# Layer norm, causal attention with null key, expert-choice routed feed-forward

A Trainium2 kernel in Tile, and a series of changes to it. Each change is traced through the code, then its result is given.

A loop over head pairs runs causal attention one pair per trip: `te` forms scores in PSUM, `ve` reduces them against a bias tile, `se` takes the exponentials, and earlier pairs' probabilities are transposed and multiplied with the values. Norms, projections and router logits of neighbouring sequences fill the same trips, and bias tiles masked in the first `HP` pairs are kept in the DRAM tile `causal` for all later sequences. Afterwards a bitwise threshold search picks each expert's tokens, which are gathered from `table` and passed through two layers built from seven-product block multiplications. Semaphores and slots are generated from the tracked accesses to tiles, and the `Pinned` wrappers hold the instructions of an engine in program order.

## The inputs

The reference program's inputs, by name, type and shape:

~~~text
x: float32 [16, 512, 512]
fside_16xSxS_0: float32 [16, 512, 512]
cond_64: float32 [16, 64]
mask_BxS_bk0: bool [16, 512]
L0_cond_g_in: float32 [512]
L0_cond_null_attn_bias: float32 [16]
L0_cond_Wq: float32 [512, 1024]
L0_cond_Wkv: float32 [512, 128]
L0_cond_Wo: float32 [1024, 512]
L0_cond_g_out: float32 [512]
L0_ffn_norm_weight: float32 [512]
L0_ffn_router_weight: float32 [16, 512]
L0_ffn_router_bias: float32 [16]
L0_ffn_fc1_weight: float32 [16, 2048, 512]
L0_ffn_fc1_bias: float32 [16, 2048]
L0_ffn_fc2_weight: float32 [16, 512, 2048]
L0_ffn_fc2_bias: float32 [16, 512]
~~~

## The kernel

This version passes the check below. Parts that the changes do not touch are left out, as marked.

~~~python
from contextlib import ExitStack
import concourse.bass as bass
import concourse.tile as tile
from concourse import mybir
from concourse.masks import make_identity
from concourse._compat import with_exitstack
F32 = mybir.dt.float32
BF16 = mybir.dt.bfloat16
F16 = mybir.dt.float16
I32 = mybir.dt.int32
U8 = mybir.dt.uint8
AF = mybir.ActivationFunctionType
ALU = mybir.AluOpType
AX = mybir.AxisListType
PSUM = bass.MemoryType.PSUM
DRAM = bass.MemoryType.DRAM
P = 128
EPS = 1e-5
BIG = float(2.0**100)
@with_exitstack
def tile_adaln_ffn(
    ctx: ExitStack,
# ... lines 23 to 41 left out
):
    nc = tc.nc
    B, N, D = x.shape
    H = 2 * bias.shape[0]
    DH = null_kv.shape[1]
    E, _, F = fc1.shape
    NT = B * N
    TT = NT // P
    CAP = NT // E
    DC = D // P
    FC = F // P
    QB = N // P
    HP = H // 2
    NC = P // E
    CR = TT // NC
    G = CAP // P
# ... lines 58 to 61 left out
    SW = off[-1] + ext[-1]
    PB = 3 * (QB - 1) + QB
    toff = [sum(QB - k for k in range(kb)) for kb in range(QB)]
    TB = SW // P
    SQ = 32
    SN = P // SQ
    x_t = x.rearrange("b n d -> (b n) d")
    out_t = out.rearrange("b n d -> (b n) d")
    dram = ctx.enter_context(tc.tile_pool(name="dram", bufs=1, space=DRAM))
    table = dram.tile([NT, D], F32, name="table")
    gtab = dram.tile([NT, E], F32, name="gtab")
    ctab = dram.tile([E * TT, P], F32, name="ctab")
    causal = dram.tile([HP, P, 2, SW], F32, name="causal")
    keep = ctx.enter_context(tc.tile_pool(name="keep", bufs=1))
    ident = keep.tile([P, P], F32, name="ident")
    make_identity(nc, ident)
    lt = keep.tile([P, E, TT], F32, name="lt")
    ones = keep.tile([P, P], F32, name="ones")
    nc.vector.memset(ones, 1.0)
    same = keep.tile([P, P], F32, name="same")
# ... lines 82 to 90 left out
    ahead_of = keep.tile([P, P], F32, name="ahead_of")
    nc.gpsimd.affine_select(
        out=ahead_of, in_=same, pattern=[[1, P]], compare_op=ALU.is_ge, fill=0.0,
        base=-1, channel_multiplier=-1,
    )
    same16 = keep.tile([P, P], F16, name="same16")
    nc.vector.tensor_copy(same16, same)
    ahead16 = keep.tile([P, P], F16, name="ahead16")
    nc.vector.tensor_copy(ahead16, ahead_of)
    bits = keep.tile([P, 31], I32, name="bits")
    for k in range(31):
        nc.vector.memset(bits[:, k : k + 1], 1 << k)
    class Pinned:
        def __init__(self, engine):
            self.engine = engine
        def __getattr__(self, name):
            made = getattr(self.engine, name)
            return lambda *args, **kwargs: tc.keep_in_program_order(made(*args, **kwargs))
    te, ve, se, ge = [Pinned(a) for a in (nc.tensor, nc.vector, nc.scalar, nc.gpsimd)]
    with ExitStack() as st:
        const = st.enter_context(tc.tile_pool(name="const", bufs=1))
        work = st.enter_context(tc.tile_pool(name="work", bufs=2))
        xnp = st.enter_context(tc.tile_pool(name="xnp", bufs=QB))
        small = st.enter_context(tc.tile_pool(name="small", bufs=4))
        seq = st.enter_context(tc.tile_pool(name="seq", bufs=2))
        biasp = st.enter_context(tc.tile_pool(name="biasp", bufs=2))
        probs = st.enter_context(tc.tile_pool(name="probs", bufs=2))
        probd = st.enter_context(tc.tile_pool(name="probd", bufs=1))
        probt = st.enter_context(tc.tile_pool(name="probt", bufs=2))
        qap = st.enter_context(tc.tile_pool(name="qap", bufs=2))
        outp = st.enter_context(tc.tile_pool(name="outp", bufs=2 * HP - 2))
        ps_s = st.enter_context(tc.tile_pool(name="ps_s", bufs=4, space=PSUM))
        ps_t = st.enter_context(tc.tile_pool(name="ps_t", bufs=1, space=PSUM))
        ps_m = st.enter_context(tc.tile_pool(name="ps_m", bufs=3, space=PSUM))
        wkv_c = wkv.rearrange("(c p) n -> p c n", p=P)
        wvk_sb = const.tile([P, DC, 2 * DH], F32, name="wvk_sb")
        g_in_sb = const.tile([P, DC], F32, name="g_in_sb")
        wq_sb = const.tile([P, DC, H * DH], F32, name="wq_sb")
        nb_sb = const.tile([P, H], F32, name="nb_sb")
        nn_sb = const.tile([P, H], F32, name="nn_sb")
        vk_col = const.tile([P, 1], F32, name="vk_col")
        nv_col = const.tile([P, 1], F32, name="nv_col")
        wo_sb = const.tile([P, HP, D], F32, name="wo_sb")
        g_out_sb = const.tile([P, D], F32, name="g_out_sb")
        nw_sb = const.tile([P, D], F32, name="nw_sb")
        rw_sb = const.tile([P, DC, E], F32, name="rw_sb")
        rb_sb = const.tile([P, E], F32, name="rb_sb")
        nc.scalar.dma_start(out=g_in_sb, in_=g_in)
        for j in range(2):
            nc.scalar.dma_start(
                out=wvk_sb[:, :, j * DH : (j + 1) * DH], in_=wkv_c[:, :, (1 - j) * DH : (2 - j) * DH]
            )
            nc.scalar.dma_start(
                out=vk_col[j * DH : (j + 1) * DH, :],
                in_=null_kv[1 - j].rearrange("(d o) -> d o", o=1),
            )
        for c in range(DC):
            nc.scalar.dma_start(out=wq_sb[:, c, :], in_=wq[c * P : (c + 1) * P, :])
        nc.scalar.dma_start(out=nb_sb, in_=null_bias.partition_broadcast(P))
        for j in range(2):
            nc.scalar.dma_start(
                out=nv_col[j * DH : (j + 1) * DH, :], in_=null_kv[1].rearrange("(d o) -> d o", o=1)
            )
        nc.scalar.dma_start(out=wo_sb, in_=wo.rearrange("(c p) n -> p c n", p=P))
        nc.scalar.dma_start(out=g_out_sb, in_=g_out.partition_broadcast(P))
        nc.scalar.dma_start(out=nw_sb, in_=norm_w.partition_broadcast(P))
        nc.scalar.dma_start(out=rw_sb, in_=router_w.rearrange("(c p) e -> p c e", p=P))
        nc.scalar.dma_start(out=rb_sb, in_=router_b.partition_broadcast(P))
        mhalf = const.tile([P, 1], F32, name="mhalf")
        nc.vector.memset(mhalf, -0.5)
        one_sb = const.tile([P, P], BF16, name="one_sb")
        nc.vector.memset(one_sb, 0.0)
        for j in range(2):
            nc.vector.memset(one_sb[j * DH : j * DH + 1, :], 1.0)
        kms = []
        for i in range(2):
            km = const.tile([P, N], BF16, name=f"km{i}")
            nc.vector.memset(km, 0.0)
            kms.append(km)
        class Norm:
            def __init__(self, tag):
                self.tag = tag
            def column(self, name, n=1):
                return small.tile([P, n], F32, name=f"{self.tag}_{name}", tag=f"{self.tag}_{name}")
            def inv_sqrt(self, src, mul):
                t = self.column("t")
                ve.tensor_scalar(t, src, mul, EPS, ALU.mult, ALU.add)
                r = self.column("r")
                ge.tensor_tensor(r, t, mhalf, ALU.pow)
                return r
            def measure(self, src):
                self.src = src
                s6 = self.column("s6", nc.vector.BN_STATS_DIM)
                ve.bn_stats(s6, src)
                self.mv = self.column("mv", nc.vector.BN_AGGR_DIM)
                ve.bn_aggr(self.mv, s6)
                self.r = self.inv_sqrt(self.mv[:, 1:2], 1.0)
            def apply(self, dst):
                ve.tensor_scalar(dst, self.src, self.mv[:, 0:1], self.r, ALU.subtract, ALU.mult)
        def load_bias(p):
            bt = biasp.tile([P, 2, SW], F32, name=f"bias_{p}", tag="bias")
            if p >= HP:
                nc.sync.dma_start(out=bt, in_=causal[p % HP])
                return bt
            nc.sync.dma_start(out=bt, in_=bias[p])
            for q in range(QB):
                diag = bt[:, :, off[q] + ext[q] - P : off[q] + ext[q]]
                ge.affine_select(
                    out=diag, in_=diag, pattern=[[0, 2], [-1, P]],
                    compare_op=ALU.is_ge, fill=-BIG, base=0, channel_multiplier=1,
                )
            nc.sync.dma_start(out=causal[p], in_=bt)
            return bt
        class Sequence:
            def __init__(self, b):
                self.b = b
                self.xts, self.xns, self.ots, self.xfs, self.zs, self.zps = {}, {}, [], {}, {}, {}
            def load(self, t):
                b = self.b
                rows = slice(b * N + t * P, b * N + (t + 1) * P)
                xt = work.tile([P, D], F32, name=f"x_{b}_{t}", tag="x")
                nc.sync.dma_start(out=xt, in_=x_t[rows, :])
                nc.sync.dma_start(out=out_t[rows, :], in_=xt)
                self.xts[t] = xt
            def turn(self, t):
                if t == 0:
                    self.xnt = seq.tile([P, DC, N], F32, name=f"xnt_{self.b}", tag="xnt")
                tp = ps_t.tile([P, DC, P], F32, name=f"xtp_{self.b}_{t}", tag="t")
                for c in range(DC):
                    te.transpose(tp[:, c, :], self.xns[t][:, c * P : (c + 1) * P], ident)
                ve.tensor_tensor(
                    self.xnt[:, :, t * P : (t + 1) * P], tp,
                    g_in_sb.unsqueeze(2).to_broadcast([P, DC, P]), ALU.mult,
                )
            def mask(self):
                m8 = small.tile([DH + 1, N], U8, name=f"m8_{self.b}", tag="m8", bufs=1)
                self.km = kms[self.b % 2]
                for r in (0, DH):
                    nc.sync.dma_start(out=m8[r : r + 1, :], in_=mask[self.b : self.b + 1, :])
                for r in (0, DH):
                    ve.tensor_scalar(
                        self.km[r : r + 1, :], m8[r : r + 1, :], BIG, -BIG, ALU.mult, ALU.add
                    )
            def keys_values(self, i):
                if i == 0:
                    self.ka = seq.tile([P, N], F32, name=f"ka_{self.b}", tag="ka")
                    self.vt = seq.tile([DH, N], F32, name=f"vt_{self.b}", tag="vt")
                toks = slice(i * N // 2, (i + 1) * N // 2)
                kp = ps_m.tile([P, N // 2], F32, name=f"kp_{self.b}_{i}", tag="m")
                for c in range(DC):
                    te.matmul(
                        kp, wvk_sb[:, c, :], self.xnt[:, c, toks], start=(c == 0), stop=(c == DC - 1)
                    )
                se.activation(self.ka[DH:, toks], kp[DH:, :], AF.Identity, bias=vk_col[DH:, :])
                ve.tensor_scalar(self.vt[:, toks], kp[:DH, :], vk_col[:DH, :], None, ALU.add)
                nc.sync.dma_start(out=self.ka[:DH, toks], in_=self.ka[DH:, toks])
            def turn_values(self):
                tp = ps_t.tile([P, QB, DH], F32, name=f"vtp_{self.b}", tag="t")
                for t in range(QB):
                    te.transpose(tp[:, t, :], self.vt[:, t * P : (t + 1) * P], ident[:DH, :DH])
                self.vp = seq.tile([P, QB, DH], F32, name=f"vp_{self.b}", tag="vp")
                se.copy(self.vp, tp)
            def project(self, t, i):
                b = self.b
                if i == 0:
                    self.zs[t] = work.tile([P, D], F32, name=f"z_{b}_{t}", tag="z")
                cols = slice(i * D // 2, (i + 1) * D // 2)
                op = ps_m.tile([P, D // 2], F32, name=f"op_{b}_{t}_{i}", tag="m")
                for c in range(HP):
                    te.matmul(
                        op, self.ots[c][:, t * P : (t + 1) * P], wo_sb[:, c, cols],
# ... lines 262 to 266 left out
            def project_part(self, t, cs):
                b = self.b
                op = ps_m.tile([P, D], F32, name=f"opp_{b}_{t}_{cs[0]}", tag="m")
                for c in cs:
                    te.matmul(
                        op, self.ots[c][:, t * P : (t + 1) * P], wo_sb[:, c, :],
                        start=(c == cs[0]), stop=(c == cs[-1]),
                    )
                if cs[0] == 0:
                    self.zps[t] = xnp.tile([P, D], F32, name=f"zp_{b}_{t}", tag="xn")
                    se.copy(self.zps[t], op)
                else:
                    self.zs[t] = self.zps[t]
                    ve.tensor_tensor(self.zs[t], op, self.zps[t], ALU.add)
            def turn_router(self, t):
                b = self.b
                xf = self.xfs.pop(t)
                self.rp = ps_m.tile([P, DC, P], F32, name=f"xfp_{b}_{t}", tag="m")
                for c in range(DC):
                    te.transpose(self.rp[:, c, :], xf[:, c * P : (c + 1) * P], ident)
                self.xft = work.tile([P, DC, P], F32, name=f"xft_{b}_{t}", tag="xft")
                se.copy(self.xft, self.rp)
            def logits(self, t):
                lp = self.rp[:, 0, :E]
                for c in range(DC):
                    te.matmul(
                        lp, self.xft[:, c, :], rw_sb[:, c, :], start=(c == 0), stop=(c == DC - 1)
                    )
                ve.tensor_tensor(lt[:, :, self.b * QB + t], lp, rb_sb, ALU.add)
        class InNorm:
            def __init__(self, sq, t):
                self.sq, self.t, self.norm = sq, t, Norm("ln")
            def a(self):
                self.norm.measure(self.sq.xts.pop(self.t))
            def b(self):
                xn = xnp.tile([P, D], F32, name=f"xn_{self.sq.b}_{self.t}", tag="xn")
                self.norm.apply(xn)
                self.sq.xns[self.t] = xn
            def c(self):
                pass
            d = root = c
        class OutNorm:
            def __init__(self, sq, t):
                self.sq, self.t, self.norm = sq, t, Norm("lo")
            def a(self):
                self.z = self.sq.zs.pop(self.t)
                self.norm.measure(self.z)
            def b(self, tail=False):
                self.norm.apply(self.z)
                (ve if tail else ge).tensor_tensor(self.z, self.z, g_out_sb, ALU.mult)
            def c(self):
                sq, t = self.sq, self.t
                self.xf = work.tile([P, D], F32, name=f"xf_{sq.b}_{t}", tag="xf")
                self.ss = small.tile([P, 1], F32, name=f"ss_{sq.b}_{t}", tag="ss")
                se.activation(self.xf, self.z, AF.Square, accum_out=self.ss)
            def root(self):
                self.rr = Norm("rms").inv_sqrt(self.ss, 1.0 / D)
            def d(self):
                sq, t = self.sq, self.t
                ve.scalar_tensor_tensor(self.xf, self.z, self.rr, nw_sb, ALU.mult, ALU.mult)
                row = sq.b * N + t * P
                nc.sync.dma_start(out=table[row : row + P, :], in_=self.xf)
                sq.xfs[t] = self.xf
        class Pair:
            def __init__(self, sq, hp):
                self.sq, self.hp = sq, hp
                self.name = f"{sq.b}_{hp}"
                self.sps = {}
            def queries(self):
                qp = ps_m.tile([P, N], F32, name=f"qp_{self.name}", tag="m")
                for c in range(DC):
                    te.matmul(
                        qp, wq_sb[:, c, self.hp * P : (self.hp + 1) * P], self.sq.xnt[:, c, :],
                        start=(c == 0), stop=(c == DC - 1),
                    )
                    if c == DC // 2 - 1:
                        yield
                self.qa = qap.tile([P, N], F32, name=f"qa_{self.name}", tag="qa")
                se.activation(self.qa, qp, AF.Copy, scale=scale)
            def scores(self, *blocks):
                sq = self.sq
                sps = [
                    ps_s.tile([P, N], F32, name=f"sp_{self.name}_{j}_{blocks[0]}", tag="s")
# ... lines 350 to 367 left out
            def reduce(self, q, bias_t):
                if q == QB - 1:
                    self.pt = probs.tile([P, 2, PB, P], F32, name=f"p_{self.name}", tag="p")
                    self.nm = small.tile([P, 2, QB], F32, name=f"nm_{self.name}", tag="nm")
                    self.sm = small.tile([P, 2, QB], F32, name=f"sm_{self.name}", tag="sm")
                def blocks(a):
                    return a.rearrange("p (k c) -> p k c", c=P)
                for j in range(2):
# ... lines 376 to 381 left out
                    )
            def row(self, j, q):
                return self.pt[:, j, q : q + 3 * q + 1 : 3, :]
            def exps(self, q):
                for j in range(2):
                    cols = self.row(j, q)
                    se.activation(
                        cols, cols, AF.Exp, bias=self.nm[:, j, q : q + 1], scale=-1.0,
                        accum_out=self.sm[:, j, q : q + 1],
                    )
            def sums(self):
                hp = self.hp
                ne = small.tile([P, 2, QB], F32, name=f"ne_{self.name}", tag="ne")
# ... lines 395 to 400 left out
                self.rs = small.tile([P, 2, QB], F32, name=f"rs_{self.name}", tag="rs")
# ... lines 402 to 410 left out
            def turn(self):
                self.squares = probd.tile([P, SN, 2, TB, SQ], F32, name=f"sq_{self.name}", tag="sq")
                for at, to, n in ((0, 0, 7), (8, 7, 2), (12, 9, 1)):
                    for j in range(2):
                        ve.transpose(
                            self.squares[:, :, j, to : to + n, :].rearrange("p b n i -> p n b i"),
                            self.pt[:, j, at : at + n, :].rearrange("p n (b i) -> p n b i", i=SQ),
                        )
                self.ptt = probt.tile([P, SN, 2, TB, SQ], F32, name=f"pt_{self.name}", tag="pt")
            def move(self, engine, some):
                for i in some:
                    a, b = divmod(i, SN)
                    engine.dma_start(
                        out=self.ptt[b * SQ : (b + 1) * SQ, a],
                        in_=self.squares[a * SQ : (a + 1) * SQ, b],
                    )
            def turn_last(self):
                self.ptt = probt.tile([P, SN, 2, TB, SQ], F32, name=f"pt_{self.name}", tag="pt")
                for j in range(2):
                    for i, kbs in enumerate(((0,), (1,), (2, 3))):
                        todo = [(kb, q) for kb in kbs for q in range(kb, QB)]
                        pool, tag = ((ps_t, "t"), (ps_s, "s"))[i % 2]
                        tp = pool.tile([P, len(todo), P], F32, name=f"tp_{j}_{i}", tag=tag)
# ... lines 434 to 442 left out
            def attend(self):
                ap = ps_m.tile([P, N], F32, name=f"ap_{self.name}", tag="m")
                for kb in range(QB):
                    for j in range(2):
                        te.matmul(
                            ap[j * DH : (j + 1) * DH, kb * P :], self.sq.vp[:, kb, :],
                            self.ptt[:, :, j, toff[kb] : toff[kb] + QB - kb, :].rearrange(
                                "p a n i -> p n a i"
                            ),
                            start=(kb == 0), stop=(kb == QB - 1),
                        )
                ot = outp.tile([P, N], F32, name=f"ot_{self.name}", tag="ot")
                se.activation(ot, ap, AF.Identity, bias=nv_col)
                self.sq.ots.append(ot)
        def steps(*parts):
            for part in parts:
                if hasattr(part, "__next__"):
                    yield from part
                else:
                    part()
                yield
        def some(todo, n=None):
            while n is None or n > 0:
                if next(todo, todo) is todo:
                    return
                n = None if n is None else n - 1
# ... lines 469 to 472 left out
        for b in range(B):
# ... lines 474 to 485 left out
            if b + 1 <= end:
                ts, ks, v = ((0, 1, 2, 3), (2, 4), 5) if b else ((1, 2, 3, 4), (3, 5), 6)
                for t, k in enumerate(ts):
                    first.setdefault(at + k, []).append(lambda b=b, t=t: seqs[b + 1].turn(t))
                for i, k in enumerate(ks):
                    first.setdefault(at + k, []).append(lambda b=b, i=i: seqs[b + 1].keys_values(i))
                first.setdefault(at + v, []).append(lambda b=b: seqs[b + 1].turn_values())
                first.setdefault(at + 4, []).append(lambda b=b: seqs[b + 1].mask())
            if b + 2 <= end:
                for t, k in enumerate((1, 2, 4, 7) if b else (4, 5, 6, 7)):
                    ins[at + k] = [(b + 2, t)]
        ins[0], ins[1] = [(1, 0), (1, 1)], [(1, 2), (1, 3)]
        for p, tiles in ins.items():
            loads.setdefault(max(p - 2, -1), []).extend(tiles)
        for t in range(QB):
            seqs[0].load(t)
        biases = {0: load_bias(0)}
        ve.tensor_scalar_mul(vk_col, vk_col, -1.0)
        ve.tensor_scalar_mul(nn_sb, nb_sb, -1.0)
        seqs[0].mask()
        for pair in ((0, 1), (2, 3)):
            begun = [InNorm(seqs[0], t) for t in pair]
            for n in begun:
                n.a()
            for n in begun:
                n.b()
        for t in range(QB):
            seqs[0].turn(t)
        for i in range(2):
            seqs[0].keys_values(i)
        seqs[0].turn_values()
        ahead = Pair(seqs[0], 0)
        some(ahead.queries())
        for b, t in loads.get(-1, ()):
            seqs[b].load(t)
        now, behind, turned, late = None, None, None, ()
        for p in range(B * HP + 1):
            b, hp = divmod(p, HP)
            now, ahead = ahead, None
            if p + 1 < B * HP:
                biases[p + 1] = load_bias(p + 1)
                ahead = Pair(seqs[(p + 1) // HP], (p + 1) % HP)
            for c, t in loads.get(p, ()):
                seqs[c].load(t)
# ... lines 530 to 535 left out
            if now:
                now.scores(3)
                now.scores(2, 0)
                now.reduce(3, bt)
                now.exps(3)
                now.reduce(2, bt)
                now.reduce(0, bt)
                now.exps(2)
                now.exps(0)
            for n in late:
                n.root()
            if now and behind:
                behind.turn()
                behind.move(nc.sync, range(6, SN * SN))
                behind.move(ge, range(6))
            for n in late:
                n.d()
            some(asked, 1)
            if now:
                now.scores(1)
            else:
                behind.turn_last()
            some(asked)
            if now:
                now.reduce(1, bt)
                now.exps(1)
            some(second, 1)
            if p in routes:
                seqs[routes[p][0]].turn_router(routes[p][1])
            for n in chains:
                n.a()
# ... lines 567 to 580 left out
            if p in routes:
                seqs[routes[p][0]].logits(routes[p][1])
            some(second)
            for n in chains:
                n.c()
            late = chains
            for t in {HP - 2: (0,), HP - 1: (1,), HP: (2, 3)}.get(p - end * HP, ()):
                seqs[end].project_part(t, range(early))
            if not now:
                behind.attend()
            turned, behind = behind, now
        last = seqs[end]
        ve, se, ge = nc.vector, nc.scalar, nc.gpsimd
        for t in range(QB):
            last.project_part(t, range(early, HP))
            n = OutNorm(last, t)
            n.a()
            n.b(tail=True)
            n.c()
            n.root()
            n.d()
        for t in range(QB):
            last.turn_router(t)
            last.logits(t)
    wp1 = ctx.enter_context(tc.tile_pool(name="wp1", bufs=4))
    wp2 = ctx.enter_context(tc.tile_pool(name="wp2", bufs=4))
    w2t = ctx.enter_context(tc.tile_pool(name="w2t", bufs=1))
    rt = ctx.enter_context(tc.tile_pool(name="rt", bufs=1))
    FQ = 4
    FW = F // 2 // FQ
    def weights(e):
        w1, w2 = [], []
        for i in range(FQ):
            w = wp1.tile([P, DC, 2, FW], F32, name=f"w1_{e}_{i}", tag="w1")
# ... lines 615 to 620 left out
        for i in range(FQ):
            w = wp2.tile([P, 2, FW // P, D], F32, name=f"w2_{e}_{i}", tag="w2")
# ... lines 623 to 629 left out
    blk = rt.tile([P, E, G], F32, name="blk")
    ridx = rt.tile([P, E, G], I32, name="ridx")
    slot = rt.tile([P, G], F32, name="slot")
    nc.gpsimd.iota(slot, pattern=[[P, G]], base=0, channel_multiplier=1,
                   allow_small_or_imprecise_dtypes=True)
    e64 = rt.tile([P, E, G], F32, name="e64")
    nc.gpsimd.iota(e64, pattern=[[TT, E], [0, G]], base=0, channel_multiplier=0,
                   allow_small_or_imprecise_dtypes=True)
    b1_sb = rt.tile([P, E, FC], F32, name="b1_sb")
    nc.sync.dma_start(out=b1_sb, in_=fc1_b.rearrange("p (e c) -> p e c", e=E))
    sel = w2t.tile([P, CR, P], F32, name="sel", tag="t2")
    gate = w2t.tile([P, E, TT], F32, name="gate", tag="t3")
    first = weights(0)
    xg_p = ctx.enter_context(tc.tile_pool(name="xg_p", bufs=1))
    sp = ctx.enter_context(tc.tile_pool(name="sp", bufs=2))
    hid = ctx.enter_context(tc.tile_pool(name="hid", bufs=FC // 2))
    yp = ctx.enter_context(tc.tile_pool(name="yp", bufs=3))
    te, ve, ge = [Pinned(a) for a in (nc.tensor, nc.vector, nc.gpsimd)]
    def find(e):
        cg = sp.tile([P, G, P], F32, name=f"cg_{e}", tag="cg", bufs=1)
        for g in range(G):
            ge.indirect_dma_start(
                out=cg[:, g, :], out_offset=None, in_=ctab[:, :],
                in_offset=bass.IndirectOffsetOnAxis(ap=ridx[:, e, g : g + 1], axis=0),
            )
        return cg
    def locate(e, cg):
        ve.tensor_tensor(cg, cg, slot.unsqueeze(2).to_broadcast([P, G, P]), ALU.is_le)
        wi = sp.tile([P, G], F32, name=f"wi_{e}", tag="wi")
        ve.tensor_reduce(wi, cg, AX.X, ALU.add)
        tok = sp.tile([P, G], I32, name=f"tok_{e}", tag="tok", bufs=3)
        ve.scalar_tensor_tensor(tok, blk[:, e, :], float(P), wi, ALU.mult, ALU.add)
        return tok
    def fetch(e, tok):
        xg = xg_p.tile([P, G, D], F32, name=f"xg_{e}", tag="xg")
        for g in range(G):
            ge.indirect_dma_start(
                out=xg[:, g, :], out_offset=None, in_=table[:, :],
                in_offset=bass.IndirectOffsetOnAxis(ap=tok[:, g : g + 1], axis=0),
            )
        return xg
    HC, HD, HT = FC // 2, DC // 2, CAP // 2
    def weight_sums(e, i, w):
        a = [[w[:, k * HD : (k + 1) * HD, h] for k in range(2)] for h in range(2)]
        t = wp1.tile([P, 3, HD, FW], F32, name=f"ws_{e}_{i}", tag="ws", bufs=3)
        s1, (s2, s3, s4) = a[1][0], [t[:, n] for n in range(3)]
        return (a, (s1, s2, s3, s4)), [
            lambda: ve.tensor_tensor(s3, a[0][0], a[1][0], ALU.subtract),
            lambda: ve.tensor_tensor(s1, a[1][0], a[1][1], ALU.add),
            lambda: ve.tensor_tensor(s2, s1, a[0][0], ALU.subtract),
            lambda: ve.tensor_tensor(s4, a[0][1], s2, ALU.subtract),
        ]
    def each(todo):
        for part in todo:
            part()
    with ExitStack() as st:
        big = st.enter_context(tc.tile_pool(name="big", bufs=1))
        sm = st.enter_context(tc.tile_pool(name="sm", bufs=2))
        ps_c = st.enter_context(tc.tile_pool(name="ps_c", bufs=2, space=PSUM))
        ps_w = st.enter_context(tc.tile_pool(name="ps_w", bufs=2, space=PSUM))
        CN = CR * P
        l2 = big.tile([P, CR, P], F32, name="l2")
        lt_v = lt.rearrange("p e (c r) -> p (e c) r", r=CR)
        for i in range(CR // 4):
            tp = ps_w.tile([P, 4, P], F32, name=f"ltp_{i}", tag="w")
# ... lines 695 to 701 left out
        def count(flags, than, op, red):
            nc.vector.tensor_scalar(flags, l2, than, None, op, ALU.add, accum_out=red)
        gt = sel.rearrange("p r i -> p (r i)")
        cand = None
        for k in range(31, -1, -1):
            red = sm.tile([P, 1], F16, name=f"red_{k}", tag="red")
            count(gt, 0.0 if cand is None else cand.bitcast(F32), ALU.is_ge, red)
            cnt = ps_c.tile([P, 1], F32, name=f"cnt_{k}", tag="cnt")
            nc.tensor.matmul(cnt, same16, red, start=True, stop=True)
            nxt = sm.tile([P, 1], I32, name=f"cand_{k}", tag="cand", bufs=3)
# ... lines 712 to 714 left out
            else:
                if k > 0:
                    up = sm.tile([P, 1], I32, name=f"up_{k}", tag="up")
# ... lines 718 to 720 left out
                back = sm.tile([P, 1], I32, name=f"back_{k}", tag="back")
# ... lines 722 to 727 left out
        eq = big.tile([P, CN], F32, name="eq")
        red2 = sm.tile([P, 2], F16, name="red2")
        count(gt, thr, ALU.is_gt, red2[:, 0:1])
        count(eq, thr, ALU.is_equal, red2[:, 1:2])
        offp = ps_c.tile([P, 3], F32, name="offp", tag="offp", bufs=1)
        nc.tensor.matmul(offp[:, 0:2], ahead16, red2, start=True, stop=True)
        nc.tensor.matmul(offp[:, 2:3], same16, red2[:, 0:1], start=True, stop=True)
        offs = sm.tile([P, 2], F32, name="offs")
        nc.vector.tensor_copy(offs, offp[:, 0:2])
        room = sm.tile([P, 1], F32, name="room")
# ... lines 738 to 741 left out
        s_eq = big.tile([P, CN], F32, name="s_eq")
        ve.tensor_tensor_scan(s_eq, one_v, eq, 0.0, ALU.mult, ALU.add)
        upto = big.tile([P, CR, P], F32, name="upto")
# ... lines 745 to 751 left out
        def tile_ends(es):
# ... lines 753 to 758 left out
            ends = ps_w.tile([P, n, TT], F32, name=f"ends_{es.start}", tag="w")
# ... lines 760 to 764 left out
        def slot_tiles(e, ends):
            flags = hid.tile([P, G, TT], F32, name=f"flags_{e}", tag="h")
            ve.tensor_tensor(
                flags, ends.unsqueeze(1).to_broadcast([P, G, TT]),
                slot.unsqueeze(2).to_broadcast([P, G, TT]), ALU.is_le,
            )
            ve.tensor_reduce(blk[:, e, :], flags, AX.X, ALU.add)
            ve.tensor_tensor(ridx[:, e, :], blk[:, e, :], e64[:, e, :], ALU.add)
# ... lines 773 to 775 left out
        for es in (slice(1, E // 2), slice(E // 2, E)):
            ends = tile_ends(es)
            kept = yp.tile([P, es.stop - es.start, TT], F32, name=f"kept_{es.start}", tag="y")
# ... lines 779 to 792 left out
    xe_p = ctx.enter_context(tc.tile_pool(name="xe_p", bufs=1))
    up = ctx.enter_context(tc.tile_pool(name="up", bufs=1))
    hsp = ctx.enter_context(tc.tile_pool(name="hsp", bufs=FC // 4))
    ps_x = ctx.enter_context(tc.tile_pool(name="ps_x", bufs=1, space=PSUM))
    ps_a = ctx.enter_context(tc.tile_pool(name="ps_a", bufs=2, space=PSUM))
    ps_r = ctx.enter_context(tc.tile_pool(name="ps_r", bufs=3, space=PSUM))
    def other_slot_tiles(i):
        es, kept = groups[i]
        for g in range(G):
            flags = sp.tile([P, es.stop - es.start, TT], F32, name=f"flags_{i}_{g}", tag="cg", bufs=1)
            ve.tensor_scalar(flags, kept, slot[:, g : g + 1], None, ALU.is_le)
            ve.tensor_reduce(blk[:, es, g], flags, AX.X, ALU.add)
        ve.tensor_tensor(ridx[:, es, :], blk[:, es, :], e64[:, es, :], ALU.add)
    def over_e(a):
        return a.unsqueeze(1).to_broadcast([P, E, TT])
    def shares():
        top = sp.tile([P, TT], F32, name="top", bufs=1)
# ... lines 810 to 814 left out
        for i in range(CR // 4):
            tp = ps_x.tile([P, 4, P], F32, name=f"selp_{i}", tag="x")
# ... lines 817 to 821 left out
        gs = sp.tile([P, TT], F32, name="gs", bufs=1)
        ve.tensor_reduce(gs, gate.rearrange("p e t -> p t e"), AX.X, ALU.add)
        none = sp.tile([P, TT], F32, name="none", bufs=1)
# ... lines 825 to 827 left out
        share = w2t.tile([P, TT, E], F32, name="share", tag="t4")
# ... lines 829 to 831 left out
    class Expert:
        def __init__(self, e, ws):
            self.e = e
            self.w1, self.w2 = ws
            self.sums, self.hs, self.hsums = {}, {}, {}
        def load_b2(self):
            self.b2 = sp.tile([P, D], F32, name=f"b2_{self.e}", tag="b2", bufs=1)
            nc.sync.dma_start(out=self.b2, in_=fc2_b[self.e].partition_broadcast(P))
        def turn(self, g):
            if g == 0:
                self.xe = xe_p.tile([P, DC, CAP], F32, name=f"xe_{self.e}", tag="xe")
            tp = ps_x.tile([P, DC, P], F32, name=f"xgp_{self.e}_{g}", tag="x")
            for c in range(DC):
                te.transpose(tp[:, c, :], self.xg[:, g, c * P : (c + 1) * P], ident)
            dst = self.xe[:, :, g * P : (g + 1) * P]
            if self.e == 0 and g % 2 == 1:
                nc.scalar.copy(dst, tp)
            else:
                ve.tensor_copy(dst, tp)
        def slot_sums(self):
            b = [[self.xe[:, i * HD : (i + 1) * HD, j * HT : (j + 1) * HT] for j in range(2)]
                 for i in range(2)]
            t = xe_p.tile([P, 3, HD, HT], F32, name=f"xt_{self.e}", tag="xt")
# ... lines 855 to 858 left out
            ve.tensor_tensor(t4, b[1][0], t2, ALU.subtract)
            self.b, self.t = b, (t1, t2, t3, t4)
        def weight_sums(self, i):
            self.sums[i], todo = weight_sums(self.e, i, self.w1[i])
            return todo
        def first_layer(self, m, beside):
            a, (s1, s2, s3, s4) = self.sums[m]
            b, (t1, t2, t3, t4) = self.b, self.t
            name = f"{self.e}_{m}"
            def product(out, w, x, start=True):
                for r in range(2):
                    for c in range(HD):
                        te.matmul(
                            out[:, r, :], w[:, c, r * P : (r + 1) * P], x[:, c, :],
                            start=start and r == c == 0, stop=(c == HD - 1),
                            skip_group_check=not start or r > 0,
                        )
            def bank(pool, tag, of):
                return pool.tile([P, 2, HT], F32, name=f"{of}_{name}", tag=tag)
            def gelu(a, h, r):
                f = h * HC + 2 * m + r
                nc.scalar.activation(a[0], a[1], AF.Gelu, bias=b1_sb[:, self.e, f : f + 1])
            each(beside[0])
            pa, pb, pc = bank(ps_a, "pa", "pa"), bank(ps_r, "r", "pb"), bank(ps_a, "pc", "pc")
            product(pa, a[0][0], b[0][0])
            product(pb, s2, t2)
            u2 = up.tile([P, 2, HT], F32, name=f"u2_{name}", tag="u2")
            nc.scalar.copy(u2, pa)
            ve.tensor_tensor(u2, u2, pb, ALU.add)
            each(beside[1])
            product(pc, s1, t1)
            pd = bank(ps_r, "r", "pd")
            product(pd, s3, t3)
            u3 = up.tile([P, 2, HT], F32, name=f"u3_{name}", tag="u3")
            ve.tensor_tensor(u3, u2, pd, ALU.add)
            low, high = self.hs[m] = [
                hid.tile([P, 2, CAP], F32, name=f"h_{self.e}_{h}_{m}", tag="h") for h in range(2)
            ]
            left, right = slice(0, HT), slice(HT, CAP)
            ve.tensor_tensor(high[:, :, right], u3, pc, ALU.add)
            each(beside[2])
            pe = bank(ps_r, "r", "pe")
            product(pe, a[1][1], t4)
            ve.tensor_tensor(high[:, :, left], u3, pe, ALU.add)
            each(beside[3])
            product(pa, a[0][1], b[1][0], start=False)
            product(pc, s4, b[1][1], start=False)
            ve.tensor_tensor(low[:, :, right], u2, pc, ALU.add)
            for r in range(2):
                gelu((high[:, r, :], high[:, r, :]), 1, r)
            for r in range(2):
                gelu((low[:, r, left], pa[:, r, :]), 0, r)
            for r in range(2):
                gelu((low[:, r, right], low[:, r, right]), 0, r)
        def hidden_sums(self, m):
            low, high = self.hs[m]
            a = [[h[:, :, j * HT : (j + 1) * HT] for h in (low, high)] for j in range(2)]
            t = hsp.tile([P, 3, 2, HT], F32, name=f"hs_{self.e}_{m}", tag="hs")
            s1, (s2, s3, s4) = a[1][0], [t[:, i] for i in range(3)]
            self.hsums[m] = a, (s1, s2, s3, s4)
            return [
                lambda: ve.tensor_tensor(s3, a[0][0], a[1][0], ALU.subtract),
                lambda: ve.tensor_tensor(s1, a[1][0], a[1][1], ALU.add),
                lambda: ve.tensor_tensor(s2, s1, a[0][0], ALU.subtract),
                lambda: ve.tensor_tensor(s4, a[0][1], s2, ALU.subtract),
            ]
        def second_sums(self, m):
            w = self.w2[m]
            b = [[w[:, h, :, j * D // 2 : (j + 1) * D // 2] for j in range(2)] for h in range(2)]
            if m == 0:
                self.t2 = [
                    w2t.tile([P, FQ, FW // P, D // 2], F32, name=f"w2t_{self.e}_{i}", tag=f"t{i}")
                    for i in (2, 3, 4)
                ]
                self.bs = {}
            t1, (t2, t3, t4) = b[0][1], [t[:, m] for t in self.t2]
            self.bs[m] = b, (t1, t2, t3, t4)
            return [
                lambda: ve.tensor_tensor(t3, b[1][1], b[0][1], ALU.subtract),
                lambda: ve.tensor_tensor(t1, b[0][1], b[0][0], ALU.subtract),
                lambda: ve.tensor_tensor(t2, b[1][1], t1, ALU.subtract),
                lambda: ve.tensor_tensor(t4, b[1][0], t2, ALU.subtract),
            ]
        def second_layer(self, i, beside):
# ... lines 943 to 956 left out
            def bank(pool, tag):
                return pool.tile([P, D // 2], F32, name=f"{tag}_y_{name}_{done}", tag=tag)
# ... lines 959 to 971 left out
            u2 = up.tile([P, D // 2], F32, name=f"u2_y_{name}", tag="u2")
# ... lines 973 to 977 left out
            u3 = up.tile([P, D // 2], F32, name=f"u3_y_{name}", tag="u3")
            ve.tensor_tensor(u3, u2, pd, ALU.add)
            y1 = yp.tile([P, D], F32, name=f"y1_{name}", tag="y")
# ... lines 981 to 986 left out
            y0 = yp.tile([P, D], F32, name=f"y0_{name}", tag="y")
# ... lines 988 to 998 left out
    cgs, toks = {1: find(1)}, {}
    def some_share():
        next(share)
    for e in range(E):
# ... lines 1003 to 1006 left out
        def place(n):
            if n < E:
                toks[n] = locate(n, cgs.pop(n))
        def next_tokens():
            if nxt:
                nxt.tok = toks.pop(e + 1)
                nxt.xg = fetch(e + 1, nxt.tok)
        def gates():
            now.gg = sp.tile([P, G, E], F32, name=f"gg_{e}", tag="gg")
            for g in range(G):
                ge.indirect_dma_start(
                    out=now.gg[:, g, :], out_offset=None, in_=gtab[:, :],
                    in_offset=bass.IndirectOffsetOnAxis(ap=now.tok[:, g : g + 1], axis=0),
                )
        if e == 0:
            now.first_layer(0, ([some_share], [], [some_share], []))
            hs = now.hidden_sums(0)
            now.first_layer(1, (now.weight_sums(3), [some_share], hs[:2], hs[2:]))
            gates()
            t = [now.second_sums(m) for m in range(FQ)]
            hs = now.hidden_sums(1)
            now.first_layer(2, (t[0][:3], [lambda: place(1)] + t[1][:1], t[1][1:3] + hs[:1], hs[1:3]))
            next_tokens()
            h2 = now.hidden_sums(2)
            now.first_layer(3, (hs[3:] + t[2][:2], t[2][2:3] + t[3][:3], h2[:2], h2[2:]))
            late = [part[3] for part in t]
        else:
            gates()
            next_tokens()
            t, t1 = now.second_sums(0), now.second_sums(1)
            now.first_layer(0, ([], t, t1[:2], t1[2:]))
            hs = now.hidden_sums(0)
            now.first_layer(1, (now.weight_sums(3), hs[:2], hs[2:3], hs[3:]))
            for m in range(2, FQ):
                t, hs = now.second_sums(m), now.hidden_sums(m - 1)
                now.first_layer(m, (t[:2], t[2:] + hs[:2], hs[2:3], hs[3:]))
            late = []
        each(now.hidden_sums(FQ - 1) + late)
        besides = [{}, {}]
        def beside(i, n, part, *args):
            besides[i].setdefault(n, []).append(lambda: part(*args))
        def find_late():
            if e + 2 < E:
                cgs[e + 2] = find(e + 2)
# ... lines 1051 to 1064 left out
def kernel(**inputs):
# ... lines 1066 to 1068 left out
    def a(name):
        return np.asarray(inputs[name])
    E, F, D = a("L0_ffn_fc1_weight").shape
# ... lines 1072 to 1097 left out
    for name, value in given:
        value = np.ascontiguousarray(value)
        arrays[f"in_{name}_dram"] = value
        args.append(
            nc.dram_tensor(
# ... lines 1103 to 1105 left out
    args.append(
        nc.dram_tensor("out_0_dram", a("x").shape, mybir.dt.float32, kind="ExternalOutput").ap()
# ... lines 1108 to 1113 left out
~~~

## The check

Each version is built for the chip and then run in the instruction-level simulator with its race detector on. The run must end, and the outputs must be finite and agree with the reference within bounds. A version can fail by a data race (a PSUM bank conflict among them), a semaphore race, a deadlock, NaN or inf, wrong values, a read of memory that it has not written, or a refusal by the build. The simulator fills memory that was never written with NaN and refuses most reads of bytes that still belong to an earlier tile. Tile gives a tile its slot at its first write; tiles of one tag take their slots in the order in which the code first writes them, while other ready work may be reordered; a deadlock over slots is found when the kernel is built.

## Change 1, to the kernel above

~~~diff
--- before.py
+++ after.py
@@ -140,7 +140,12 @@
             nc.scalar.dma_start(
                 out=wvk_sb[:, :, j * DH : (j + 1) * DH], in_=wkv_c[:, :, (1 - j) * DH : (2 - j) * DH]
             )
-            nc.scalar.dma_start(
+        nc.scalar.dma_start(out=g_in_sb, in_=g_in)
+        wq_c = wq.rearrange("(c p) n -> p c n", p=P)
+        for cols in (slice(0, 2 * P), slice(2 * P, H * DH)):
+            nc.scalar.dma_start(out=wq_sb[:, :, cols], in_=wq_c[:, :, cols])
+        for j in range(2):
+            nc.gpsimd.dma_start(
                 out=vk_col[j * DH : (j + 1) * DH, :],
                 in_=null_kv[1 - j].rearrange("(d o) -> d o", o=1),
             )
~~~

The change groups the `wvk_sb` loads together, adds a second `g_in_sb` load and two column-sliced `wq_sb` loads, and moves the `vk_col` loads to the GpSimd queue. Two things are to be checked: whether `wq_sb` and `g_in_sb`, with their existing loads still in place, hold the right values at every read, and whether `vk_col` has fully landed before its in-place negation.

The kept loop writes `wq_sb[:, c, :]` from rows c * P to (c + 1) * P of `wq`. The view `wq_c` is `"(c p) n -> p c n"`, so its element (p, c, n) is row c * P + p, column n, which is the same element. The slices 0 to 2 * P and 2 * P to H * DH cover every column once. Both `g_in_sb` loads take `g_in`. Each byte is therefore written twice with one value, the second write is a tracked access ordered behind the first, and the reads in `queries` and `turn` stand after both writes in the code and depend on them.

The two `vk_col` loads fill partitions 0 to DH - 1 and DH to 2 * DH - 1. The next access is `ve.tensor_scalar_mul(vk_col, vk_col, -1.0)`, which reads all of them and so depends on both DMAs. The Trainium skill, "DMA: Bandwidth & Descriptors", says that only the full count of 16 means the data has landed, and the generated waits ask for that on any queue. The negation runs once, before `keys_values` reads the column.

Verdict: it passes the check.

Result: the version passed the check.

## Change 2, on top of change 1

~~~diff
--- before.py
+++ after.py
@@ -135,7 +135,10 @@
         nw_sb = const.tile([P, D], F32, name="nw_sb")
         rw_sb = const.tile([P, DC, E], F32, name="rw_sb")
         rb_sb = const.tile([P, E], F32, name="rb_sb")
-        nc.scalar.dma_start(out=g_in_sb, in_=g_in)
+        x0 = {}
+        for t in range(QB):
+            x0[t] = work.tile([P, D], F32, name=f"x_0_{t}", tag="x" if t < 2 else "xf")
+            nc.sync.dma_start(out=x0[t], in_=x_t[t * P : (t + 1) * P, :])
         for j in range(2):
             nc.scalar.dma_start(
                 out=wvk_sb[:, :, j * DH : (j + 1) * DH], in_=wkv_c[:, :, (1 - j) * DH : (2 - j) * DH]
@@ -149,18 +152,17 @@
                 out=vk_col[j * DH : (j + 1) * DH, :],
                 in_=null_kv[1 - j].rearrange("(d o) -> d o", o=1),
             )
-        for c in range(DC):
-            nc.scalar.dma_start(out=wq_sb[:, c, :], in_=wq[c * P : (c + 1) * P, :])
-        nc.scalar.dma_start(out=nb_sb, in_=null_bias.partition_broadcast(P))
+        nc.gpsimd.dma_start(out=nb_sb, in_=null_bias.partition_broadcast(P))
         for j in range(2):
-            nc.scalar.dma_start(
+            nc.gpsimd.dma_start(
                 out=nv_col[j * DH : (j + 1) * DH, :], in_=null_kv[1].rearrange("(d o) -> d o", o=1)
             )
-        nc.scalar.dma_start(out=wo_sb, in_=wo.rearrange("(c p) n -> p c n", p=P))
-        nc.scalar.dma_start(out=g_out_sb, in_=g_out.partition_broadcast(P))
-        nc.scalar.dma_start(out=nw_sb, in_=norm_w.partition_broadcast(P))
-        nc.scalar.dma_start(out=rw_sb, in_=router_w.rearrange("(c p) e -> p c e", p=P))
-        nc.scalar.dma_start(out=rb_sb, in_=router_b.partition_broadcast(P))
+        def later_weights():
+            ge.dma_start(out=wo_sb, in_=wo.rearrange("(c p) n -> p c n", p=P))
+            ge.dma_start(out=g_out_sb, in_=g_out.partition_broadcast(P))
+            ge.dma_start(out=nw_sb, in_=norm_w.partition_broadcast(P))
+            ge.dma_start(out=rw_sb, in_=router_w.rearrange("(c p) e -> p c e", p=P))
+            ge.dma_start(out=rb_sb, in_=router_b.partition_broadcast(P))
         mhalf = const.tile([P, 1], F32, name="mhalf")
         nc.vector.memset(mhalf, -0.5)
         one_sb = const.tile([P, P], BF16, name="one_sb")
@@ -194,18 +196,16 @@
                 ve.tensor_scalar(dst, self.src, self.mv[:, 0:1], self.r, ALU.subtract, ALU.mult)
         def load_bias(p):
             bt = biasp.tile([P, 2, SW], F32, name=f"bias_{p}", tag="bias")
-            if p >= HP:
-                nc.sync.dma_start(out=bt, in_=causal[p % HP])
-                return bt
-            nc.sync.dma_start(out=bt, in_=bias[p])
+            nc.sync.dma_start(out=bt, in_=causal[p % HP] if p >= HP else bias[p])
+            return bt
+        def mask_bias(p, bt):
             for q in range(QB):
                 diag = bt[:, :, off[q] + ext[q] - P : off[q] + ext[q]]
                 ge.affine_select(
                     out=diag, in_=diag, pattern=[[0, 2], [-1, P]],
                     compare_op=ALU.is_ge, fill=-BIG, base=0, channel_multiplier=1,
                 )
-            nc.sync.dma_start(out=causal[p], in_=bt)
-            return bt
+            ge.dma_start(out=causal[p], in_=bt)
         class Sequence:
             def __init__(self, b):
                 self.b = b
@@ -220,13 +220,19 @@
             def turn(self, t):
                 if t == 0:
                     self.xnt = seq.tile([P, DC, N], F32, name=f"xnt_{self.b}", tag="xnt")
-                tp = ps_t.tile([P, DC, P], F32, name=f"xtp_{self.b}_{t}", tag="t")
+                odd = self.b == 0 and t % 2 == 1
+                pool, tag = (ps_m, "m") if odd else (ps_t, "t")
+                tp = pool.tile([P, DC, P], F32, name=f"xtp_{self.b}_{t}", tag=tag)
                 for c in range(DC):
                     te.transpose(tp[:, c, :], self.xns[t][:, c * P : (c + 1) * P], ident)
-                ve.tensor_tensor(
-                    self.xnt[:, :, t * P : (t + 1) * P], tp,
-                    g_in_sb.unsqueeze(2).to_broadcast([P, DC, P]), ALU.mult,
-                )
+                dst = self.xnt[:, :, t * P : (t + 1) * P]
+                if odd:
+                    for c in range(DC):
+                        se.activation(dst[:, c, :], tp[:, c, :], AF.Copy, scale=g_in_sb[:, c : c + 1])
+                else:
+                    ve.tensor_tensor(
+                        dst, tp, g_in_sb.unsqueeze(2).to_broadcast([P, DC, P]), ALU.mult
+                    )
             def mask(self):
                 m8 = small.tile([DH + 1, N], U8, name=f"m8_{self.b}", tag="m8", bufs=1)
                 self.km = kms[self.b % 2]
@@ -502,20 +508,20 @@
         ins[0], ins[1] = [(1, 0), (1, 1)], [(1, 2), (1, 3)]
         for p, tiles in ins.items():
             loads.setdefault(max(p - 2, -1), []).extend(tiles)
-        for t in range(QB):
-            seqs[0].load(t)
+        seqs[0].xts = x0
         biases = {0: load_bias(0)}
-        ve.tensor_scalar_mul(vk_col, vk_col, -1.0)
-        ve.tensor_scalar_mul(nn_sb, nb_sb, -1.0)
-        seqs[0].mask()
         for pair in ((0, 1), (2, 3)):
             begun = [InNorm(seqs[0], t) for t in pair]
             for n in begun:
                 n.a()
             for n in begun:
                 n.b()
+        mask_bias(0, biases[0])
+        ve.tensor_scalar_mul(vk_col, vk_col, -1.0)
         for t in range(QB):
             seqs[0].turn(t)
+        ve.tensor_scalar_mul(nn_sb, nb_sb, -1.0)
+        seqs[0].mask()
         for i in range(2):
             seqs[0].keys_values(i)
         seqs[0].turn_values()
@@ -553,6 +559,13 @@
                 behind.turn()
                 behind.move(nc.sync, range(6, SN * SN))
                 behind.move(ge, range(6))
+            if p + 1 < HP:
+                mask_bias(p + 1, biases[p + 1])
+            if p == 1:
+                later_weights()
+            if 0 <= p - HP < NT // P:
+                rows = slice((p - HP) * P, (p - HP + 1) * P)
+                nc.sync.dma_start(out=out_t[rows, :], in_=x_t[rows, :])
             for n in late:
                 n.d()
             some(asked, 1)
~~~

The change loads the first sequence early into `x0`, defers weights to `later_weights`, splits out `mask_bias`, alternates `turn` between two engines, and adds direct copies into `out_t`. Two things are to be checked: whether each bias tile is masked and stored to `causal` before `reduce` and `load_bias` read it, and whether the `x0` tiles release their `x` and `xf` slots to later tiles.

`mask_bias(0, biases[0])` stands before the loop, and trip p calls `mask_bias(p + 1, biases[p + 1])` while p + 1 < HP. Tile k is thus loaded and masked in trip k - 1 and read by `reduce` in trip k, with the dependency on the same tile. `ge.dma_start(out=causal[p], in_=bt)` stores slice k in trip k - 1. Its first reader is `load_bias(HP + k)` in trip HP + k - 1, which is HP trips later, and `causal` is a tracked DRAM tile, so the load waits for the store.

`x0[0]` and `x0[1]` take the two `x` slots, and `x0[2]` and `x0[3]` the two `xf` slots. Their readers are `bn_stats` in `a` and the `tensor_scalar` of `apply` in `b`, all before the loop. The `pow` these need stands on `ge` ahead of `mask_bias(0, ...)`, so no bias load holds it back. The slots then go to sequence 1 and to `OutNorm.c`. The loads of `x_1_2` and `x_1_3` wait for `x_1_0` and `x_1_1`, but `load_bias` is unpinned on the sync queue and can be issued ahead of them.

Verdict: it passes the check.

Result: the version passed the check.

## Change 3, on top of change 2

~~~diff
--- before.py
+++ after.py
@@ -105,8 +105,13 @@
             self.engine = engine
         def __getattr__(self, name):
             made = getattr(self.engine, name)
-            return lambda *args, **kwargs: tc.keep_in_program_order(made(*args, **kwargs))
-    te, ve, se, ge = [Pinned(a) for a in (nc.tensor, nc.vector, nc.scalar, nc.gpsimd)]
+            def call(*args, **kwargs):
+                self.last = tc.keep_in_program_order(made(*args, **kwargs))
+                return self.last
+            return call
+    te, ve, se, ge, sy = [
+        Pinned(a) for a in (nc.tensor, nc.vector, nc.scalar, nc.gpsimd, nc.sync)
+    ]
     with ExitStack() as st:
         const = st.enter_context(tc.tile_pool(name="const", bufs=1))
         work = st.enter_context(tc.tile_pool(name="work", bufs=2))
@@ -196,15 +201,16 @@
                 ve.tensor_scalar(dst, self.src, self.mv[:, 0:1], self.r, ALU.subtract, ALU.mult)
         def load_bias(p):
             bt = biasp.tile([P, 2, SW], F32, name=f"bias_{p}", tag="bias")
-            nc.sync.dma_start(out=bt, in_=causal[p % HP] if p >= HP else bias[p])
+            sy.dma_start(out=bt, in_=causal[p % HP] if p >= HP else bias[p])
             return bt
         def mask_bias(p, bt):
-            for q in range(QB):
-                diag = bt[:, :, off[q] + ext[q] - P : off[q] + ext[q]]
-                ge.affine_select(
-                    out=diag, in_=diag, pattern=[[0, 2], [-1, P]],
-                    compare_op=ALU.is_ge, fill=-BIG, base=0, channel_multiplier=1,
-                )
+            with tc.issue_after(ge.last.ins):
+                for q in range(QB):
+                    diag = bt[:, :, off[q] + ext[q] - P : off[q] + ext[q]]
+                    ge.affine_select(
+                        out=diag, in_=diag, pattern=[[0, 2], [-1, P]],
+                        compare_op=ALU.is_ge, fill=-BIG, base=0, channel_multiplier=1,
+                    )
             ge.dma_start(out=causal[p], in_=bt)
         class Sequence:
             def __init__(self, b):
@@ -215,7 +221,6 @@
                 rows = slice(b * N + t * P, b * N + (t + 1) * P)
                 xt = work.tile([P, D], F32, name=f"x_{b}_{t}", tag="x")
                 nc.sync.dma_start(out=xt, in_=x_t[rows, :])
-                nc.sync.dma_start(out=out_t[rows, :], in_=xt)
                 self.xts[t] = xt
             def turn(self, t):
                 if t == 0:
@@ -557,7 +562,7 @@
                 n.root()
             if now and behind:
                 behind.turn()
-                behind.move(nc.sync, range(6, SN * SN))
+                behind.move(sy, range(6, SN * SN))
                 behind.move(ge, range(6))
             if p + 1 < HP:
                 mask_bias(p + 1, biases[p + 1])
@@ -565,7 +570,7 @@
                 later_weights()
             if 0 <= p - HP < NT // P:
                 rows = slice((p - HP) * P, (p - HP + 1) * P)
-                nc.sync.dma_start(out=out_t[rows, :], in_=x_t[rows, :])
+                sy.dma_start(out=out_t[rows, :], in_=x_t[rows, :])
             for n in late:
                 n.d()
             some(asked, 1)
@@ -608,7 +613,7 @@
                 behind.attend()
             turned, behind = behind, now
         last = seqs[end]
-        ve, se, ge = nc.vector, nc.scalar, nc.gpsimd
+        ve, se, ge, sy = nc.vector, nc.scalar, nc.gpsimd, nc.sync
         for t in range(QB):
             last.project_part(t, range(early, HP))
             n = OutNorm(last, t)
~~~

The change pins some sync-queue DMAs through `sy`, places the selects of `mask_bias` behind `ge.last` with `tc.issue_after`, and drops the `out_t` store from `load`. Two things are to be checked: whether the copies in the main loop alone put `x` in every row of `out_t`, and whether the orders fixed on `sy` and `ge` contain no cycle of waits.

The window `0 <= p - HP < NT // P` names each row tile once, and the DMA goes from `x_t` to `out_t` without an SBUF tile. It needs no slot.

Tag `x` has two slots. `loads[-1]` lists four tiles, because `max(p - 2, -1)` is -1 for both `ins[0]` and `ins[1]`. `x_1_0` and `x_1_1` take the slots, and `x_1_2` waits for `x_1_0`. That slot is freed by `apply` in the norm that `ins[0]` puts in trip 0. `apply` needs the `pow` on `ge`, which is pinned behind the selects of `mask_bias(1, ...)` in the same trip. The edge from `tc.issue_after` points back to an earlier instruction and opens no way round.

The selects read bias tile 1, loaded by `load_bias(1)`. That DMA now goes through `sy`, so it keeps its program place on the sync queue, after the `x_1_2` load of the preceding loop, although that load itself is not pinned. The circle is closed. Pair 1's `reduce(3, bt)` never runs, so its first scores keep all four `ps_s` slots and `scores(1)` gets none.

Verdict: it deadlocks.

Result: the version deadlocked.

~~~text
DeadlockException: Deadlock detected!
Tile x_1_2_324 (needed by I-325, InstDMACopy from kernel.py::223) is waiting for a slot of tag 'x' of pool 'work' (bufs=2); all of that tag's slots are held by x_1_0_320, x_1_1_322.
Tile m8_2_1951 (needed by I-1952, InstDMACopy from kernel.py::245) is waiting for a slot of tag 'm8' of pool 'small' (bufs=1); all of that tag's slots are held by m8_1_934.
Tile sp_0_1_0_1_503 (needed by I-505, InstMatmult from kernel.py::109) is waiting for a slot of tag 's' of pool 'ps_s' (bufs=4); all of that tag's slots are held by sp_0_1_0_2_433, sp_0_1_0_3_427, sp_0_1_1_2_434, sp_0_1_1_3_428.
If the tiles on a line above must be live at the same time, raise bufs= for their tag or give some of them another tag.
  line 1132, in kernel: with tile.TileContext(nc) as tc:
~~~

## Change 4, on top of change 2

~~~diff
--- before.py
+++ after.py
@@ -215,7 +215,6 @@
                 rows = slice(b * N + t * P, b * N + (t + 1) * P)
                 xt = work.tile([P, D], F32, name=f"x_{b}_{t}", tag="x")
                 nc.sync.dma_start(out=xt, in_=x_t[rows, :])
-                nc.sync.dma_start(out=out_t[rows, :], in_=xt)
                 self.xts[t] = xt
             def turn(self, t):
                 if t == 0:
@@ -508,8 +507,12 @@
         ins[0], ins[1] = [(1, 0), (1, 1)], [(1, 2), (1, 3)]
         for p, tiles in ins.items():
             loads.setdefault(max(p - 2, -1), []).extend(tiles)
-        seqs[0].xts = x0
+        for t in range(QB):
+            seqs[0].load(t)
         biases = {0: load_bias(0)}
+        ve.tensor_scalar_mul(vk_col, vk_col, -1.0)
+        ve.tensor_scalar_mul(nn_sb, nb_sb, -1.0)
+        seqs[0].mask()
         for pair in ((0, 1), (2, 3)):
             begun = [InNorm(seqs[0], t) for t in pair]
             for n in begun:
~~~

The change drops the `out_t` store from `load`, fills sequence 0 through `load` instead of `x0`, and adds two scalings and a `mask` call before the first norms. Two things are to be checked: whether the copies in the main loop give every row of `out_t` its `x`, and whether `vk_col` carries the sign that `keys_values` needs when it is used as bias.

Trip p copies row tile p - HP from `x_t` to `out_t`, one tile a trip from trip HP, while the loop goes on to p = B * HP. A sequence has four row tiles and `HP` = 8 trips, so the trips outnumber the tiles and every row gets its `x`.

`vk_col` is loaded as the null key and value. The added `ve.tensor_scalar_mul(vk_col, vk_col, -1.0)` runs before the norms, and the same line still stands after `mask_bias(0, biases[0])`. The operation is in place, so two passes give (-1) * (-1) = 1. The repeated `nn_sb` line reads `nb_sb`, and the repeated `mask` rewrites the same bytes, so those two are harmless.

`keys_values` now adds the null key and value instead of subtracting them. `attend` adds `nv_col` back once, which fits only values that had it subtracted. For a row whose weights sum to s, the attention output carries 2 * s times the null value too much, and the keys are shifted as well. Everything stays finite, and the output is wrong.

Verdict: it gives wrong values.

Result: the version gave wrong values.

~~~text
output 0 (16, 512, 512): relative error 1.825e-01 (under 2e-2 is asked for); farthest at (3, 507, 1): -1.1871309280395508 for 1.731079339981079
~~~

## Change 5, to the kernel above

~~~diff
--- before.py
+++ after.py
@@ -210,18 +210,23 @@
                 rows = slice(b * N + t * P, b * N + (t + 1) * P)
                 xt = work.tile([P, D], F32, name=f"x_{b}_{t}", tag="x")
                 nc.sync.dma_start(out=xt, in_=x_t[rows, :])
-                nc.sync.dma_start(out=out_t[rows, :], in_=xt)
                 self.xts[t] = xt
             def turn(self, t):
                 if t == 0:
                     self.xnt = seq.tile([P, DC, N], F32, name=f"xnt_{self.b}", tag="xnt")
-                tp = ps_t.tile([P, DC, P], F32, name=f"xtp_{self.b}_{t}", tag="t")
+                odd = self.b == 0 and t % 2 == 1
+                pool, tag = (ps_m, "m") if odd else (ps_t, "t")
+                tp = pool.tile([P, DC, P], F32, name=f"xtp_{self.b}_{t}", tag=tag)
                 for c in range(DC):
                     te.transpose(tp[:, c, :], self.xns[t][:, c * P : (c + 1) * P], ident)
-                ve.tensor_tensor(
-                    self.xnt[:, :, t * P : (t + 1) * P], tp,
-                    g_in_sb.unsqueeze(2).to_broadcast([P, DC, P]), ALU.mult,
-                )
+                dst = self.xnt[:, :, t * P : (t + 1) * P]
+                if odd:
+                    for c in range(DC):
+                        se.activation(dst[:, c, :], tp[:, c, :], AF.Copy, scale=g_in_sb[:, c : c + 1])
+                else:
+                    ve.tensor_tensor(
+                        dst, tp, g_in_sb.unsqueeze(2).to_broadcast([P, DC, P]), ALU.mult
+                    )
             def mask(self):
                 m8 = small.tile([DH + 1, N], U8, name=f"m8_{self.b}", tag="m8", bufs=1)
                 self.km = kms[self.b % 2]
~~~

The change removes the `out_t` store from `load` and, for odd tiles of sequence 0, makes `turn` use `ps_m` and scale by `g_in_sb` on the Scalar engine. Two things are to be checked: whether the per-chunk activations write the same `xnt` values as the broadcast multiply, and whether every row of `out_t` receives its `x` before later code relies on it.

For odd t of sequence 0, `tp` is a `[P, DC, P]` tile of `ps_m`, filled by the same `DC` transposes. Each `se.activation` takes chunk c with `scale=g_in_sb[:, c : c + 1]`. The Trainium skill, "ScalarE: Activation LUTs", gives func(scale * in + bias) with a per-partition scale, so `AF.Copy` yields tp[:, c, :] times g_in_sb[:, c]. The broadcast multiply forms that same product, so `xnt` is right.

`load` keeps the DMA from `x_t` into `xt` and loses `nc.sync.dma_start(out=out_t[rows, :], in_=xt)`. That line ran for every row tile and was the one printed write that put `x` into `out_t`. The diff adds no other copy, and no printed line of the loop writes those rows.

`out` is an `ExternalOutput` tensor, and the simulator fills unwritten memory with NaN. Anything added to a row of `out_t` is then added to NaN, and a row that receives nothing keeps it. On a chip the residual would be whatever bytes the memory held. The output is not finite.

Verdict: it produces NaN or inf.

Result: the version produced NaN or inf.

~~~text
output 0 (16, 512, 512): relative error nan (under 2e-2 is asked for); farthest at (0, 0, 0): nan for -2.3854990005493164; 4194304 of 4194304 elements are not finite
~~~

## Change 6, on top of change 2

~~~diff
--- before.py
+++ after.py
@@ -106,7 +106,9 @@
         def __getattr__(self, name):
             made = getattr(self.engine, name)
             return lambda *args, **kwargs: tc.keep_in_program_order(made(*args, **kwargs))
-    te, ve, se, ge = [Pinned(a) for a in (nc.tensor, nc.vector, nc.scalar, nc.gpsimd)]
+    te, ve, se, ge, sy = [
+        Pinned(a) for a in (nc.tensor, nc.vector, nc.scalar, nc.gpsimd, nc.sync)
+    ]
     with ExitStack() as st:
         const = st.enter_context(tc.tile_pool(name="const", bufs=1))
         work = st.enter_context(tc.tile_pool(name="work", bufs=2))
@@ -138,7 +140,7 @@
         x0 = {}
         for t in range(QB):
             x0[t] = work.tile([P, D], F32, name=f"x_0_{t}", tag="x" if t < 2 else "xf")
-            nc.sync.dma_start(out=x0[t], in_=x_t[t * P : (t + 1) * P, :])
+            sy.dma_start(out=x0[t], in_=x_t[t * P : (t + 1) * P, :])
         for j in range(2):
             nc.scalar.dma_start(
                 out=wvk_sb[:, :, j * DH : (j + 1) * DH], in_=wkv_c[:, :, (1 - j) * DH : (2 - j) * DH]
@@ -196,7 +198,7 @@
                 ve.tensor_scalar(dst, self.src, self.mv[:, 0:1], self.r, ALU.subtract, ALU.mult)
         def load_bias(p):
             bt = biasp.tile([P, 2, SW], F32, name=f"bias_{p}", tag="bias")
-            nc.sync.dma_start(out=bt, in_=causal[p % HP] if p >= HP else bias[p])
+            sy.dma_start(out=bt, in_=causal[p % HP] if p >= HP else bias[p])
             return bt
         def mask_bias(p, bt):
             for q in range(QB):
@@ -214,8 +216,7 @@
                 b = self.b
                 rows = slice(b * N + t * P, b * N + (t + 1) * P)
                 xt = work.tile([P, D], F32, name=f"x_{b}_{t}", tag="x")
-                nc.sync.dma_start(out=xt, in_=x_t[rows, :])
-                nc.sync.dma_start(out=out_t[rows, :], in_=xt)
+                sy.dma_start(out=xt, in_=x_t[rows, :])
                 self.xts[t] = xt
             def turn(self, t):
                 if t == 0:
@@ -237,7 +238,7 @@
                 m8 = small.tile([DH + 1, N], U8, name=f"m8_{self.b}", tag="m8", bufs=1)
                 self.km = kms[self.b % 2]
                 for r in (0, DH):
-                    nc.sync.dma_start(out=m8[r : r + 1, :], in_=mask[self.b : self.b + 1, :])
+                    sy.dma_start(out=m8[r : r + 1, :], in_=mask[self.b : self.b + 1, :])
                 for r in (0, DH):
                     ve.tensor_scalar(
                         self.km[r : r + 1, :], m8[r : r + 1, :], BIG, -BIG, ALU.mult, ALU.add
@@ -254,7 +255,7 @@
                     )
                 se.activation(self.ka[DH:, toks], kp[DH:, :], AF.Identity, bias=vk_col[DH:, :])
                 ve.tensor_scalar(self.vt[:, toks], kp[:DH, :], vk_col[:DH, :], None, ALU.add)
-                nc.sync.dma_start(out=self.ka[:DH, toks], in_=self.ka[DH:, toks])
+                sy.dma_start(out=self.ka[:DH, toks], in_=self.ka[DH:, toks])
             def turn_values(self):
                 tp = ps_t.tile([P, QB, DH], F32, name=f"vtp_{self.b}", tag="t")
                 for t in range(QB):
@@ -336,7 +337,7 @@
                 sq, t = self.sq, self.t
                 ve.scalar_tensor_tensor(self.xf, self.z, self.rr, nw_sb, ALU.mult, ALU.mult)
                 row = sq.b * N + t * P
-                nc.sync.dma_start(out=table[row : row + P, :], in_=self.xf)
+                sy.dma_start(out=table[row : row + P, :], in_=self.xf)
                 sq.xfs[t] = self.xf
         class Pair:
             def __init__(self, sq, hp):
@@ -557,7 +558,7 @@
                 n.root()
             if now and behind:
                 behind.turn()
-                behind.move(nc.sync, range(6, SN * SN))
+                behind.move(sy, range(6, SN * SN))
                 behind.move(ge, range(6))
             if p + 1 < HP:
                 mask_bias(p + 1, biases[p + 1])
@@ -565,7 +566,7 @@
                 later_weights()
             if 0 <= p - HP < NT // P:
                 rows = slice((p - HP) * P, (p - HP + 1) * P)
-                nc.sync.dma_start(out=out_t[rows, :], in_=x_t[rows, :])
+                sy.dma_start(out=out_t[rows, :], in_=x_t[rows, :])
             for n in late:
                 n.d()
             some(asked, 1)
@@ -608,7 +609,7 @@
                 behind.attend()
             turned, behind = behind, now
         last = seqs[end]
-        ve, se, ge = nc.vector, nc.scalar, nc.gpsimd
+        ve, se, ge, sy = nc.vector, nc.scalar, nc.gpsimd, nc.sync
         for t in range(QB):
             last.project_part(t, range(early, HP))
             n = OutNorm(last, t)
~~~

The change issues the attention phase's sync-queue DMAs through the pinned `sy`, fixing their program order, and drops the `out_t` store from `load`. Two things are to be checked: whether every row of `out_t` is still given its `x` by the main loop, and whether the order of `load` and `load_bias` on `sy` is free of cycles with `mask_bias` and `InNorm` on `ge`.

With the store gone from `load`, `out_t` gets `x` from the loop: trip HP + r copies row tile r, for r from 0 to NT // P - 1. It is a DRAM to DRAM copy that holds no slot, so it plays no part in what follows.

On `sy` the order at the start of the loop is the loads of `x_1_0`, `x_1_1`, `x_1_2`, `x_1_3`, all from `loads.get(-1, ())`, and then `load_bias(1)` in trip 0. Tag `x` has two slots. The first two loads fill them, and the third needs the slot of `x_1_0`, so `load_bias(1)` is held behind it.

`x_1_0` is released after `apply`, which reads `self.r` from the `pow` on `ge`. `mask_bias(1, biases[1])` comes earlier in trip 0 than `n.a()`, so that `pow` is pinned behind its selects. The selects need bias tile 1, and its load is behind `x_1_2`. The circle has no exit. `ve` halts at `apply`, so pair 1's `reduce(3, bt)` frees none of the four `ps_s` slots and its `scores(1)` cannot start.

Verdict: it deadlocks.

Result: the version deadlocked.

~~~text
DeadlockException: Deadlock detected!
Tile x_1_2_324 (needed by I-325, InstDMACopy from kernel.py::108) is waiting for a slot of tag 'x' of pool 'work' (bufs=2); all of that tag's slots are held by x_1_0_320, x_1_1_322.
Tile sp_0_1_0_1_503 (needed by I-505, InstMatmult from kernel.py::108) is waiting for a slot of tag 's' of pool 'ps_s' (bufs=4); all of that tag's slots are held by sp_0_1_0_2_433, sp_0_1_0_3_427, sp_0_1_1_2_434, sp_0_1_1_3_428.
If the tiles on a line above must be live at the same time, raise bufs= for their tag or give some of them another tag.
  line 1128, in kernel: with tile.TileContext(nc) as tc:
~~~

## Change 7, to the kernel above

~~~diff
--- before.py
+++ after.py
@@ -189,10 +189,9 @@
                 ve.tensor_scalar(dst, self.src, self.mv[:, 0:1], self.r, ALU.subtract, ALU.mult)
         def load_bias(p):
             bt = biasp.tile([P, 2, SW], F32, name=f"bias_{p}", tag="bias")
-            if p >= HP:
-                nc.sync.dma_start(out=bt, in_=causal[p % HP])
-                return bt
-            nc.sync.dma_start(out=bt, in_=bias[p])
+            nc.sync.dma_start(out=bt, in_=causal[p % HP] if p >= HP else bias[p])
+            return bt
+        def mask_bias(p, bt):
             for q in range(QB):
                 diag = bt[:, :, off[q] + ext[q] - P : off[q] + ext[q]]
                 ge.affine_select(
~~~

The change reduces `load_bias` to one DMA that reads `causal` or `bias` by the value of `p`, and puts the diagonal selects and the `causal` store into a new function, `mask_bias`. Two things are to be checked: whether every bias tile has its diagonal blocks masked before `reduce` reads it, and whether `causal[p % HP]` has been written before `load_bias` reads it.

The `ge.affine_select` over the diagonal blocks now stands only in `mask_bias`. The callers are `biases = {0: load_bias(0)}` and `biases[p + 1] = load_bias(p + 1)`, and both call `load_bias`, which returns right after its DMA. No line calls `mask_bias`. Tiles 0 to HP - 1 therefore reach `reduce` with the raw bias, and later keys on the diagonal stay visible. Those values are finite, so this first fault would show only when the outputs are compared.

The one write to `causal` is `nc.sync.dma_start(out=causal[p], in_=bt)`, and it went into the same uncalled function. `causal` comes from `dram.tile([HP, P, 2, SW], F32, name="causal")` and nothing else fills it.

In trip p = HP - 1 the loop calls `load_bias(HP)`, where `p >= HP` selects `causal[p % HP]`, that is `causal[0]`. All P * 2 * SW elements of that slice are unwritten, so the DMA reads NaN throughout, during the run and before any comparison. A chip would read leftover DRAM bytes as bias.

Verdict: it produces NaN or inf.

Result: the version produced NaN or inf.

~~~text
NonfiniteError: causal_60 has 327680 nan elements, 100%
~~~
